# A change to a kernel

A Trainium2 kernel in raw Bass. Each change is traced through the code before it is run; then its result is given, and at the end why.

## The inputs

The reference program's inputs, by name, type and shape:

~~~text
x: float32 [64, 32, 256]
itok_B_1_198: int32 [64]
itok_B_0_6: int32 [64]
itok_Bx257_0_4111: int32 [64, 257]
itok_B_37_3939: int32 [64]
itok_B_0_3: int32 [64]
L0_cond_weights: float32 [200, 32, 32]
L0_ffn_W1: float32 [1024, 256]
L0_ffn_W2: float32 [256, 1024]
L0_ffn_W3: float32 [1024, 256]
L1_cond_W: float32 [256, 256]
L1_cond_A: float32 [8, 16, 256]
L1_cond_Bm: float32 [8, 256, 16]
L1_cond_scalings: float32 [8]
L1_ffn_gate: float32 [256, 32]
L1_ffn_gate_up_proj: float32 [32, 256, 192]
L1_ffn_down_proj: float32 [32, 96, 256]
L2_cond_Wq: float32 [256, 256]
L2_cond_Wk: float32 [128, 256]
L2_cond_Wv: float32 [128, 256]
L2_cond_Wo: float32 [256, 256]
L2_cond_q_norm_scale: float32 [32]
L2_cond_k_norm_scale: float32 [32]
L2_cond_k_blocks: float32 [4112, 4, 16, 32]
L2_cond_v_blocks: float32 [4112, 4, 16, 32]
L2_ffn_Wr: float32 [256, 1]
L2_ffn_br: float32 [1]
L2_ffn_W1: float32 [256, 1024]
L2_ffn_b1: float32 [1024]
L2_ffn_W2: float32 [1024, 256]
L2_ffn_b2: float32 [256]
L3_cond_W_base: float32 [256, 256]
L3_cond_Wt: float32 [256, 256]
L3_cond_A: float32 [4, 16, 256]
L3_cond_B_w: float32 [4, 256, 16]
L3_cond_Wp: float32 [256, 256]
L3_cond_scaling: float32 [4]
L3_ffn_gate_w: float32 [8, 256]
L3_ffn_w1: float32 [8, 352, 256]
L3_ffn_w2: float32 [8, 256, 176]
L3_ffn_shared_gate_up_w: float32 [1408, 256]
L3_ffn_shared_down_w: float32 [256, 704]
L3_ffn_shared_gate_w: float32 [1, 256]
~~~

## The kernel

This version passes the check below. Parts that the changes do not touch are left out, as marked.

~~~python
from contextlib import ExitStack
import numpy as np
import concourse.bass as bass
from concourse import mybir
ALU = mybir.AluOpType
ACT = mybir.ActivationFunctionType
F32 = mybir.dt.float32
BF16 = mybir.dt.bfloat16
FR = mybir.dt.float32r
I32 = mybir.dt.int32
X = mybir.AxisListType.X
P = 128
B, S, D = 64, 32, 256
T = B * S
KD = D // P
NT = T // P
CH = 512
NCH = T // CH
TPC = CH // P
BPT, BPC = P // S, CH // S
H0 = 1024
E1, K1, F1 = 32, 4, 96
E3, K3, F3, FS = 8, 2, 176, 704
R = 16
G, GS, HD = 4, 2, 32
BLOCK, WINDOW, NBLK, NROWS = 16, 128, 257, 4112
WB = WINDOW // BLOCK + S // BLOCK + 1
WK = WB * BLOCK
NEWB = S // BLOCK + 1
SEGS = NEWB * B
WG = 8
WGR = WG * WB
ROW = BLOCK * 2 * G * HD
KW = G * HD
SEL = 4
H2 = 1024
EPS = 1e-6
FAR = float(2 ** 17)
MASKED = -1e30
def pieces(total):
    return [min(P, total - a) for a in range(0, total, P)]
class Moe:
    def __init__(self, experts, chosen, shared, rank, total, step0, chunk0, acc0, piece0, split_down, high0):
        self.E, self.K, self.Z = experts, chosen, rank
        self.EW = experts + shared
        self.RW = self.EW + self.EW % 2
        self.shared = shared
        self.total = total
        self.widths = pieces(total)
        self.M = len(self.widths)
        self.step0, self.chunk0, self.acc0, self.piece0 = step0, chunk0, acc0, piece0
        self.split_down, self.high0 = split_down, high0
        self.links = 18 if shared else 16
M0 = H0 // P
SLOTS = 3
# ... lines 56 to 59 left out
TAIL_LINKS = 17
O_CREDIT = 16
MAGIC = 1.5 * 2 ** 23
TWO_PI_HI = 6.28125
TWO_PI_LO = float(2 * np.pi - 6.28125)
def constants():
# ... lines 66 to 72 left out
    seg_j, seg_b = np.repeat(np.arange(NEWB), B), np.tile(np.arange(B), NEWB)
    c = np.arange(WK)
    sel_t, sel_b = np.repeat(np.arange(TPC), BPT * SEL), np.tile(np.repeat(np.arange(BPT), SEL), TPC)
    def rows(x):
        return np.broadcast_to(np.asarray(x, np.float32).reshape(1, -1), (P, np.size(x)))
    late = {
# ... lines 79 to 87 left out
        "rank": rows(np.tile(np.arange(SEL), TPC * BPT)),
# ... lines 89 to 103 left out
    def sels(L, owner):
        x = np.zeros((P, L.M * P), np.float32)
        for j in range(3):
            x[j * L.EW + owner, np.arange(L.total)] = 1
        return x
# ... lines 109 to 115 left out
    def pack(d):
        at, out, o = {}, [], 0
        for name, x in d.items():
            x = np.asarray(x, np.float32).reshape(P, -1)
            at[name] = (o, x.shape[1])
            o += x.shape[1]
            out.append(x)
        return at, np.ascontiguousarray(np.concatenate(out, axis=1))
    return pack(late), pack(first), pack(cast)
class Chain:
    def __init__(self, eng, sem, base=0):
        self.eng, self.sem, self.base, self.n = eng, sem, base, 0
    def link(self, ins):
        self.n += 1
        ins.then_inc(self.sem, 1)
        self.eng.wait_ge(self.sem, self.base + self.n)
def build(nc, a):
    (late_at, _), (first_at, _), (cast_at, _) = constants()
    with ExitStack() as ctx:
        base = {}
        def sb(name, shape, dt=F32):
            base[name] = -(-nc.sbuf_base // 32) * 32
            return ctx.enter_context(nc.sbuf_tensor(name, shape, dt))
        def rounded(name, host, word, shape):
            assert word % 8 == 0
            return nc.alloc_sbuf_tensor_at(name, [P] + shape, FR, offset=base[host] + 4 * word).ap()
        def sem(name):
            return ctx.enter_context(nc.semaphore(name))
        ps = ctx.enter_context(nc.psum_tensor("ps", [P, 8, 512], F32))
        newblk = nc.dram_tensor("newblk", (SEGS, ROW), F32).ap()
        tab_d = nc.dram_tensor("tab_d", (B, WB), F32).ap()
        dest_d = nc.dram_tensor("dest_d", (B, NEWB * BLOCK), F32).ap()
        tok_d = nc.dram_tensor("tok_d", (B, S), I32).ap()
# ... lines 149 to 152 left out
        l1_gate = big[:, 0:KD * N1].rearrange("p (k n) -> p k n", k=KD)
        l1_up = big[:, KD * N1:2 * KD * N1].rearrange("p (k n) -> p k n", k=KD)
        l3_gate = big[:, 0:KD * N3].rearrange("p (k n) -> p k n", k=KD)
        l3_up = big[:, KD * N3:2 * KD * N3].rearrange("p (k n) -> p k n", k=KD)
        l3_down = big[:, 2 * KD * N3:].rearrange("p (m n) -> p m n", n=D)
        stage = big[:, 0:2 * ROW].rearrange("p (j n) -> p j n", j=2)
        rest = big[:, 2 * ROW:]
        early = sb("early", [P, 12288])
# ... lines 161 to 182 left out
        F = {n: mid[:, 3072 + o:3072 + o + w] for n, (o, w) in first_at.items()}
# ... lines 184 to 186 left out
        wqkv = mid[:, 0:1024].rearrange("p (k n) -> p k n", k=KD)
# ... lines 188 to 195 left out
        l1_gateh, l1_gatel = rounded("l1_gateh", "early", 0, [KD, N1]), rounded("l1_gatel", "big", 0, [KD, N1])
        l1_uph = [rounded("l1_uph0", "yT", 0, [N1]), rounded("l1_uph1", "mid", 0, [N1])]
        l1_upl = rounded("l1_upl", "big", KD * N1, [KD, N1])
        l3_gateh, l3_gatel = rounded("l3_gateh", "early", 0, [KD, N3]), rounded("l3_gatel", "big", 0, [KD, N3])
        l3_uph, l3_upl = rounded("l3_uph", "early", KD * N3, [KD, N3]), rounded("l3_upl", "big", KD * N3, [KD, N3])
        l3_down2 = [rounded("l3_downh", "mid", 0, [L3.M, D]), rounded("l3_downl", "big", 2 * KD * N3, [L3.M, D])]
        late = sb("late", [P, sum(w for _, w in late_at.values())])
        C = {n: late[:, o:o + w] for n, (o, w) in late_at.items()}
# ... lines 204 to 218 left out
        work = sb("work", [P, 2560])
        silu = work[:, 0:1536].rearrange("p (s n) -> p s n", s=SLOTS)
        hid = [work[:, 1536:2048], work[:, 2048:2560], mid[:, 4096:4608]]
        hidh = [rounded("hidh0", "work", 1536, [CH]), rounded("hidh1", "work", 2048, [CH]),
                rounded("hidh2", "mid", 4096, [CH])]
        hidh3 = hidh[0:2] + [rounded("hidh3", "yT", 1024, [CH])]
        hidl = rounded("hidl", "mid", 4608, [SLOTS, CH])
        prod = work[:, 2048:2560]
        wdiag = work[:, 0:2048].rearrange("p (i n) -> p i n", n=P)
        raw3 = work[:, 0:1280].rearrange("p (k n) -> p k n", k=KD)
        ycur = sb("ycur", [P, KD, CH])
        yhigh = rounded("yhigh", "ycur", 0, [KD, CH])
        ylow1 = rounded("ylow1", "mid", 3072, [KD, CH])
        ylow3 = rounded("ylow3", "yT", 0, [KD, CH])
        routerh = sb("routerh", [P, KD * L1.EW], FR)
        routerl = sb("routerl", [P, KD * L1.EW], FR)
# ... lines 235 to 247 left out
        awt = sb("awt", [P, KD, 64])
        wpb = sb("wpb", [64, D])
# ... lines 250 to 279 left out
        names = ("late cast x xrows cond w0 w2 small1 big1 down1 ints first small2 small2b l2w raw3 big3 sel3 kvt "
# ... lines 281 to 283 left out
                 "chain1 chain3 chain2 prep amask tabst tabld destst destld tokst tokld seggot segst rowps "
                 "rowsb trig angles fold folds foldg xs_ready qkv_ready squared ssq_ready root_ready v_ready "
                 "normed gained rot_ready roped qps_ready qsb_ready scattered ropesteps qklinks "
                 "curidx curidx2 gold0 gold1 gnew0 gnew1 shuf0 shuf1 kt_ps kt_sb qbd_ready s_ps nb_ready p_ready rr_ready pn_ready "
                 "pt_ps pt_sb o_ps o_sb qzero ytok_ps ytok_sb ldiag_ready lrow_ps lex_ready lexe_ready "
                 "pick_ready fx_ps fx_sb pwt_ps pwt_sb h_ps h_sb outl_ps outl_sb fin_ready fint_ps fint_sb s_out "
                 "stdlinks mlinks qkv_end passed ylow_ready hfull_ready hhigh_ready w0h w0l downh1 w1h w1l w3h w3l wqkv gu_done routed3 rowused masked keys").split()
        s = {n: sem(n) for n in names}
        def split_matmul(out, weights, rows, start, stop):
            (wh, wl), (xh, xl) = weights, rows
            for n, (w, x) in enumerate(((wh, xh), (wh, xl), (wl, xh))):
                last = nc.tensor.matmul(out, w, x, start=start and n == 0,
                                        stop=stop and n == 2)
            return last
        def pe_gate_up(m, w, gate, up, ylow=ylow1):
            cols = slice(m * P, m * P + w)
            for bank, weights in ((m % 2, gate), (2 + m % 2, up)):
                for k in range(KD):
                    last = split_matmul(ps[0:w, bank, :], [x[:, cols] for x in weights[k]],
                                        (yhigh[:, k, :], ylow[:, k, :]), k == 0, k == KD - 1)
            last.then_inc(s["gu_ready"], 1)
        def pe_down(pe, m, w, down, split, step, last_m, high=hidh):
            pe.wait_ge(s["hid_ready"], step + m + 1)
            for d in range(KD):
                cols = slice(d * P, (d + 1) * P)
                if not split:
                    last = nc.tensor.matmul(ps[:, 6 + d, :], down[0:w, m, cols], hid[m % SLOTS][0:w, :],
                                            start=(m == 0), stop=(m == last_m))
                else:
                    last = split_matmul(ps[:, 6 + d, :], [x[0:w, m, cols] for x in down],
                                        (high[m % SLOTS][0:w, :], hidl[0:w, m % SLOTS, :]), m == 0, m == last_m)
            if m == last_m:
                last.then_inc(s["acc_ready"], 1)
        def act_high(act, m, w, step, high=hidh):
            act.wait_ge(s["hfull_ready"], step + m + 1)
            nc.scalar.activation(high[m % SLOTS][0:w, :], silu[0:w, m % SLOTS, :], ACT.Copy)\
                .then_inc(s["hhigh_ready"], 1)
        def dve_low(dve, m, w, step, high=hidh):
            dve.wait_ge(s["hhigh_ready"], step + m + 1)
            nc.vector.tensor_tensor(hidl[0:w, m % SLOTS, :], silu[0:w, m % SLOTS, :], high[m % SLOTS][0:w, :],
                                    ALU.subtract).then_inc(s["hid_ready"], 1)
        def act_silu(act, m, w, step):
            act.wait_ge(s["gu_ready"], step + m + 1)
            nc.scalar.activation(silu[0:w, m % SLOTS, :], ps[0:w, m % 2, :], ACT.Silu).then_inc(s["silu_ready"], 1)
        def dve_residual(dve, tc, acc0):
            dve.wait_ge(s["acc_ready"], tc + acc0 + 1)
            for d in range(KD):
                cols = xT[:, d, bass.ds(tc * CH, CH)]
                last = nc.vector.tensor_tensor(cols, ps[:, 6 + d, :], cols, ALU.add)
            last.then_inc(s["acc_used"], 1)
# ... lines 334 to 356 left out
            def spread(m):
                w = L.widths[m]
                nc.tensor.matmul(ps[0:w, 4 + m % 2, :], selb[0:3 * L.EW, m * P:m * P + w], partsT[0:3 * L.EW, :],
                                 start=True, stop=True).then_inc(s["w_ready"], 1)
# ... lines 361 to 385 left out
        def moe_act(act, L, tc):
            step, n = tc * L.M + L.step0, tc + L.chunk0
            act.wait_ge(s["y_ready"], n + 1)
            for d in range(KD):
                last = nc.scalar.activation(yhigh[:, d, :], ps[:, 2 + d, :], ACT.Copy)
            last.then_inc(s["ycur_ready"], 1)
            act.wait_ge(s["shifted"], n + 1)
            last = nc.scalar.activation(rt[1][:, 0:TPC * L.E], rt[0][:, 0:TPC * L.E], ACT.Exp)
            if L.shared:
                last = nc.scalar.activation(rcol[:, 3, :], rcol[:, 4, :], ACT.Exp, scale=-1.0)
            last.then_inc(s["exp_ready"], 1)
            act_silu(act, 0, L.widths[0], step)
            act_silu(act, 1, L.widths[1], step)
            act.wait_ge(s["partsT_ready"], n + 1)
            nc.scalar.activation(partsT[0:3 * L.EW, :], ps[:, 5, :].bitcast(BF16)[0:3 * L.EW, 0:CH],
                                 ACT.Copy).then_inc(s["partsT_used"], 1)
            for m in range(2, L.M):
                if L.split_down:
                    for h in range(0 if m == 2 else m - 1, m):
                        act_high(act, h, L.widths[h], tc * L.M + L.high0, hidh3)
                act_silu(act, m, L.widths[m], step)
            if L.split_down:
                act_high(act, L.M - 1, L.widths[-1], tc * L.M + L.high0, hidh3)
        def moe_dve(dve, L, li, tc, chain_sem):
# ... lines 410 to 422 left out
            E, EW = L.E, L.EW
            flat = TPC * E
            def tiles(x, e=E):
                return x[:, 0:TPC * e].rearrange("p (t e) -> p t e", t=TPC)
            def over(col, e=E):
                return col.broadcast_to([P, TPC, e])
# ... lines 429 to 431 left out
            nc.vector.sem_inc(s["passed"], 1)
# ... lines 433 to 474 left out
                    nc.vector.tensor_tensor(row, row, ps[0:w, 4 + m % 2, :], ALU.mult).then_inc(s["hfull_ready"], 1)
# ... lines 476 to 480 left out
        SC = 1.0 / 16.0
        block = ctx.enter_context(nc.Block())
        TURNED = 16 * 2 * BPT
        @block.sync
        def _(sp):
            nc.sync.sem_inc(s["shuf1"], TURNED)
# ... lines 487 to 510 left out
            sp.dma_start(rest[0:B, 4402:4450], dest_d).then_inc(s["destld"], 16)
            sp.wait_ge(s["tokst"], 1)
            sp.dma_start(tok_d, rest[0:B, 4450:4482].bitcast(I32)).then_inc(s["tokld"], 16)
            sp.wait_ge(s["tokld"], 16)
            with nc.allow_non_contiguous_dma(reason="2048 words"):
                sp.dma_start(tok_i[:, :], tok_d.rearrange("(i b) t -> (b t) i", b=BPT)).then_inc(s["tokld"], 16)
            sp.wait_ge(s["seggot"], 32)
            sp.dma_start(newblk[0:P, :], stage[:, 0, :]).then_inc(s["segst"], 16)
            sp.dma_start(newblk[P:SEGS, :], stage[0:B, 1, :]).then_inc(s["segst"], 16)
            sp.wait_ge(s["segst"], 32)
            sp.wait_ge(s["tokst"], 1)
            sp.dma_start(l1_gate, a["gate1"]).then_inc(s["big1"], 16)
            sp.dma_start(l1_up, a["up1"]).then_inc(s["big1"], 16)
            sp.wait_ge(s["acc_used"], NCH)
            sp.dma_start(l1_down, a["down1"]).then_inc(s["down1"], 16)
            sp.wait_ge(s["acc_used"], 2 * NCH)
            sp.dma_start(mid[:, 0:1024], a["l2w"][:, 0:1024]).then_inc(s["wqkv"], 16)
            k0 = first_at["key"][0]
            assert first_at["keyless"][0] == k0 + WK
            sp.dma_start(zm[:, 0:2 * WK], a["first"][:, k0:k0 + 2 * WK]).then_inc(s["keys"], 16)
            sp.dma_start(mid[:, 1024:5632], a["l2w"][:, 1024:5632]).then_inc(s["l2w"], 16)
            sp.dma_start(big[:, 0:2 * KD * N3], a["gu3"]).then_inc(s["big3"], 16)
            sp.wait_ge(s["masked"], 1)
            with sp.Fori(0, NCH) as tc:
                for t in range(TPC):
                    slot = t % 2
                    sp.wait_ge(s["gnew0" if slot == 0 else "gnew1"], (tc * 2 + t // 2 + 1) * 16)
                    nc.sync.sem_inc(s["passed"], 1)
                    sp.wait_ge(s["o_ps"], tc * BPC + (O_CREDIT - BPC + BPT * (t + 1)))
                    for q in range(BPT):
                        for h, (i0, i1) in enumerate(((0, 6), (6, WB))):
                            sp.dma_start(kv2[t][0:(i1 - i0) * BLOCK, h, q, :],
                                         kvw[slot * 64 + q * WB + i0:slot * 64 + q * WB + i1, :, :])\
                                .then_inc(s["shuf0" if slot == 0 else "shuf1"], 16)
            sp.wait_ge(s["acc_used"], 3 * NCH)
            sp.dma_start(raw3, a["raw3"]).then_inc(s["raw3"], 16)
            sp.dma_start(l3_down, a["down3"]).then_inc(s["big3"], 16)
            with sp.Fori(0, NCH) as tc:
                sp.wait_ge(s["acc_used"], tc + 3 * NCH + 1)
                sp.dma_start(a["out"][:, :, bass.ds(tc * CH, CH)], xT[:, :, bass.ds(tc * CH, CH)])\
                    .then_inc(s["s_out"], 16)
            sp.wait_ge(s["s_out"], 16 * NCH)
        @block.gpsimd
        def _(pool):
            def gather(out, src, idx, signal, **kw):
                nc.gpsimd.indirect_dma_start(
                    out=out, out_offset=None, in_=src, in_offset=bass.IndirectOffsetOnAxis(ap=idx, axis=0), **kw
                ).then_inc(signal, 16)
            nc.gpsimd.memset(work[:, 0:2048], 0.0).then_inc(s["wzero"], 1)
            pool.wait_ge(s["condx"], 1)
            for i in range(NT):
                gather(wrows[:, i, :], a["cond_w"], cond_x[:, i:i + 1], s["wrows"])
            o1, o2 = cast_at["identb"][0], cast_at["sel1"][0]
            pool.dma_start(identb[:, :], a["cast"][:, o1:o1 + P]).then_inc(s["castb"], 16)
            pool.dma_start(tselb[:, :, :], a["cast"][:, o1 + P:o2].rearrange("p (q n) -> p q n", q=BPT))\
                .then_inc(s["castb"], 16)
            pool.dma_start(selb[:, :], a["cast"][:, o2:o2 + L1.M * P]).then_inc(s["castb"], 16)
            pool.wait_ge(s["condidx"], 1)
            gather(stage[:, 0, :], a["cache"], seg_i[:, 0:1], s["seggot"])
            gather(stage[0:B, 1, :], a["cache"], seg_i[0:B, 1:2], s["seggot"])
            pool.wait_ge(s["segst"], 32)
            pool.wait_ge(s["tokld"], 32)
            for c in range(NCH):
                pool.wait_ge(s["roped"], c + 1)
                pool.wait_ge(s["v_ready"], c + 1)
                for t in range(TPC):
                    i = c * TPC + t
# ... lines 578 to 580 left out
                    ).then_inc(s["scattered"], 16)
                pool.wait_ge(s["scattered"], (c + 1) * (16 * TPC))
            pool.wait_ge(s["scattered"], 16 * NT)
            pool.wait_ge(s["qkv_end"], 1)
            nc.gpsimd.memset(Qbd, 0.0).then_inc(s["qzero"], 1)
            pool.wait_ge(s["qzero"], 1)
            o3 = cast_at["sel3"][0]
            pool.dma_start(selb[:, 0:L3.M * P], a["cast"][:, o3:o3 + L3.M * P]).then_inc(s["sel3"], 16)
            def old_blocks(t):
                slot = t % 2
                gather(early[slot * 64:slot * 64 + BPT * WB, 0:ROW], a["cache"], cur_i[0:BPT * WB, 4 + t:5 + t],
                       s["gold0" if slot == 0 else "gold1"])
            def new_blocks(tc, t):
                slot = t % 2
                pool.wait_ge(s["gold0" if slot == 0 else "gold1"], (tc * 2 + t // 2 + 1) * 16)
                nc.gpsimd.sem_inc(s["passed"], 1)
                gather(early[slot * 64:slot * 64 + BPT * WB, 0:ROW], newblk, cur_i[0:BPT * WB, 8 + t:9 + t],
                       s["gnew0" if slot == 0 else "gnew1"], bounds_check=SEGS - 1, oob_is_err=False)
            with pool.Fori(0, NCH) as tc:
                nc.gpsimd.tensor_copy(cur_i[0:BPT * WB, 4:8], win_i[:, bass.ds(tc * TPC, TPC)])
                nc.gpsimd.tensor_copy(cur_i[0:BPT * WB, 8:12], new_i[:, bass.ds(tc * TPC, TPC)])\
                    .then_inc(s["curidx2"], 1)
                pool.wait_ge(s["curidx2"], tc + 1)
                nc.gpsimd.sem_inc(s["passed"], 1)
                for t in range(TPC):
                    if t >= 1:
                        new_blocks(tc, t - 1)
                        pool.wait_ge(s["shuf0" if t % 2 == 0 else "shuf1"],
                                     (tc * 2 + t // 2) * TURNED + (TURNED if t % 2 else 0))
                        nc.gpsimd.sem_inc(s["passed"], 1)
                    old_blocks(t)
                new_blocks(tc, TPC - 1)
                pool.wait_ge(s["shuf0"], (tc * 2 + 2) * TURNED)
                pool.wait_ge(s["gnew1"], (tc * 2 + 2) * 16)
                nc.gpsimd.sem_inc(s["passed"], 1)
        @block.scalar
        def _(act):
            act.wait_ge(s["folds"], 1)
            nc.scalar.activation(sinb[:], sinb[:], ACT.Sin)
            nc.scalar.activation(cosb[:], cosb[:], ACT.Sin).then_inc(s["trig"], 1)
            for g in range(0, 8, 2):
                act.wait_ge(s["y0"], g + 1)
# ... lines 623 to 625 left out
            act.wait_ge(s["w0"], 16)
            nc.scalar.activation(l0_high, early[:, 0:4096], ACT.Copy).then_inc(s["w0h"], 1)
            act.wait_ge(s["had"], 1)
            nc.scalar.activation(l0_down2[0], ps[:, 0:4, :].rearrange("p c (m n) -> p (c m) n", n=D), ACT.Copy).then_inc(s["down0"], 1)
            with act.Fori(0, NCH) as tc:
                act.wait_ge(s["gu_done"], tc + 1)
                nc.scalar.activation(yhigh, yT[:, :, bass.ds(tc * CH, CH)], ACT.Copy).then_inc(s["ycur_ready"], 1)
                for m in range(M0 + 1):
                    if m >= 1:
                        act_high(act, m - 1, P, tc * M0)
                    if m < M0:
                        act_silu(act, m, P, tc * M0)
            act.wait_ge(s["acc_used"], NCH)
            act.wait_ge(s["big1"], 32)
            act.wait_ge(s["tokst"], 1)
            for k in range(KD):
                nc.scalar.activation(l1_gateh[:, k, :], l1_gate[:, k, :], ACT.Copy).then_inc(s["w1h"], 1)
                nc.scalar.activation(l1_uph[k], l1_up[:, k, :], ACT.Copy).then_inc(s["w1h"], 1)
            with act.Fori(0, NCH) as tc:
                moe_act(act, L1, tc)
            def rows_in(c):
                nc.scalar.activation(ycur[:, :, :], xT[:, :, c * CH:(c + 1) * CH], ACT.Copy).then_inc(s["xs_ready"], 1)
            def queries_out(c):
                act.wait_ge(s["qps_ready"], c + 1)
                nc.scalar.activation(qT[:, :, c * CH:(c + 1) * CH], ps[:, 4:6, :], ACT.Copy)\
                    .then_inc(s["qsb_ready"], 1)
            act.wait_ge(s["acc_used"], 2 * NCH)
            rows_in(0)
            for c in range(NCH):
# ... lines 655 to 657 left out
                if c >= 2:
                    act.wait_ge(s["scattered"], (c - 1) * (16 * TPC))
                nc.scalar.activation(kvrow[c % 2][:, :, KW:2 * KW], ps[:, 0:4, 384:512], ACT.Copy)\
                    .then_inc(s["v_ready"], 1)
                if c + 1 < NCH:
                    rows_in(c + 1)
                if c >= 1:
                    queries_out(c - 1)
                act.wait_ge(s["ssq_ready"], c + 1)
                nc.scalar.activation(kcol[:, 0, :], kcol[:, 1, :], ACT.Sqrt).then_inc(s["root_ready"], 1)
            queries_out(NCH - 1)
            act.wait_ge(s["qsb_ready"], NCH)
            nc.scalar.activation(rcol[:, 3, :], rcol[:, 1, :], ACT.Copy).then_inc(s["qkv_end"], 1)
            act.wait_ge(s["masked"], 1)
            def keys_out(tc, n):
                act.wait_ge(s["kt_ps"], tc * BPC + (n + 1))
                nc.scalar.activation(KTs[:, n % 2, :], ps[:, n % 2, 0:WK], ACT.Copy).then_inc(s["kt_sb"], 1)
            def exponentials(tc, n):
                act.wait_ge(s["nb_ready"], tc * BPC + (n + 1))
                for h in range(2):
                    last = nc.scalar.activation(Pex[:, n % 2, h, :], ps[:, 2 + n % 2, h * WK:(h + 1) * WK], ACT.Exp,
                                                bias=acol[:, 1, n % 2, h:h + 1], scale=SC,
                                                accum_out=acol[:, 2, n % 2, h:h + 1])
                last.then_inc(s["p_ready"], 1)
            def probs_out(tc, n):
                act.wait_ge(s["pt_ps"], tc * BPC + (n + 1))
                nc.scalar.activation(PTs[0:96, n % 2, 0, :], ps[0:96, 4 + n % 2, 0:256], ACT.Copy)
                nc.scalar.activation(PTs[0:80, n % 2, 1, :], ps[0:80, 4 + n % 2, 256:512], ACT.Copy)\
                    .then_inc(s["pt_sb"], 1)
            with act.Fori(0, NCH) as tc:
# ... lines 688 to 702 left out
                act.wait_ge(s["pwt_ps"], tc + 1)
                nc.scalar.activation(pwT[0:64, :], ps[0:64, 4, :], ACT.Copy).then_inc(s["pwt_sb"], 1)
                act.wait_ge(s["h_ps"], tc + 1)
                for m in range(H2 // P):
                    last = nc.scalar.activation(hT2[:, m, :], ps[:, 5, m * 64:(m + 1) * 64], ACT.Gelu,
                                                bias=b21[:, m:m + 1])
                last.then_inc(s["h_sb"], 1)
                act.wait_ge(s["outl_ps"], tc + 1)
                nc.scalar.activation(outl[0:64, :], ps[0:64, 0, 0:256], ACT.Copy).then_inc(s["outl_sb"], 1)
            act.wait_ge(s["fin_ready"], 1)
            nc.scalar.activation(awt[:, :, :], ps[:, 0, 0:128].rearrange("p (k n) -> p k n", k=KD), ACT.Copy)
            nc.scalar.activation(wpb[:, :], ps[0:64, 1, 0:256], ACT.Copy).then_inc(s["fint_sb"], 1)
            act.wait_ge(s["acc_used"], 3 * NCH)
            act.wait_ge(s["big3"], 16)
            for k in range(KD):
                nc.scalar.activation(l3_gateh[:, k, :], l3_gate[:, k, :], ACT.Copy).then_inc(s["w3h"], 1)
                nc.scalar.activation(l3_uph[:, k, :], l3_up[:, k, :], ACT.Copy).then_inc(s["w3h"], 1)
            act.wait_ge(s["big3"], 32)
            nc.scalar.activation(l3_down2[0], l3_down, ACT.Copy).then_inc(s["w3h"], 1)
            with act.Fori(0, NCH) as tc:
                moe_act(act, L3, tc)
        @block.vector
        def _(dve):
            ch = Chain(dve, s["chain1"])
# ... lines 727 to 785 left out
            nc.vector.sem_inc(s["rowused"], 1)
# ... lines 787 to 798 left out
            def over_o(x):
                return x.unsqueeze(1).broadcast_to([P, BLOCK, B])
# ... lines 801 to 833 left out
            nc.vector.tensor_tensor(l0_low, early[:, 0:4096], l0_high, ALU.subtract).then_inc(s["w0l"], 1)
# ... lines 835 to 838 left out
            WR = BPT * WB
# ... lines 840 to 854 left out
            ch.link(nc.vector.tensor_reduce(eqt[0:B, 0:S], toks, X, ALU.add))
            nc.vector.tensor_copy(rest[0:B, 4450:4482].bitcast(I32), eqt[0:B, 0:S]).then_inc(s["tokst"], 1)
            dve.wait_ge(s["small1"], 80)
            ch.link(nc.vector.tensor_copy(adapt_f, adapt_i))
# ... lines 859 to 862 left out
            with dve.Fori(0, NCH) as tc:
                dve.wait_ge(s["ycur_ready"], tc + 1)
                nc.vector.tensor_tensor(ylow1, yT[:, :, bass.ds(tc * CH, CH)], yhigh, ALU.subtract).then_inc(s["ylow_ready"], 1)
                for m in range(M0):
                    dve.wait_ge(s["silu_ready"], tc * M0 + (m + 1))
                    nc.vector.tensor_tensor(silu[:, m % SLOTS, :], silu[:, m % SLOTS, :], ps[:, 2 + m % 2, :], ALU.mult)\
                        .then_inc(s["hfull_ready"], 1)
                    dve_low(dve, m, P, tc * M0)
                dve_residual(dve, tc, 0)
            router = small1[:, :, D + P:]
            high, low = (x[:, 0:KD * E1].rearrange("p (k e) -> p k e", k=KD) for x in (routerh, routerl))
            ch.link(nc.vector.tensor_copy(high, router))
            nc.vector.tensor_tensor(low, router, high, ALU.subtract).then_inc(s["w1l"], 1)
            for k in range(KD):
                dve.wait_ge(s["w1h"], 2 * k + 1)
                nc.vector.tensor_tensor(l1_gatel[:, k, :], l1_gate[:, k, :], l1_gateh[:, k, :],
                                        ALU.subtract).then_inc(s["w1l"], 1)
                dve.wait_ge(s["w1h"], 2 * k + 2)
                nc.vector.tensor_tensor(l1_upl[:, k, :], l1_up[:, k, :], l1_uph[k],
                                        ALU.subtract).then_inc(s["w1l"], 1)
            with dve.Fori(0, NCH) as tc:
                moe_dve(dve, L1, 0, tc, s["stdlinks"])
                dve_residual(dve, tc, L1.acc0)
            dve.wait_ge(s["trig"], 1)
            dve.wait_ge(s["small2"], 80)
            nc.vector.tensor_scalar(gain[:, :], gain[:, :], 1.0, None, ALU.add).then_inc(s["gained"], 1)
            dve.wait_ge(s["gained"], 1)
            NH = G * GS + G
# ... lines 891 to 908 left out
                def trig(table):
                    return table[:, c * TPC:(c + 1) * TPC, :].unsqueeze(2).broadcast_to([P, TPC, NH, HD // 2])
                def temp(x):
                    return x.rearrange("p (t h d) -> p t h d", t=TPC, d=HD // 2)
# ... lines 913 to 934 left out
            def per_tile(x):
                return x[:, 0:NT].unsqueeze(2).broadcast_to([P, NT, WK])
            def per_key(x):
                return x.unsqueeze(1).broadcast_to([P, NT, WK])
# ... lines 939 to 947 left out
            def block_diagonals(tc, n):
                if n >= 4:
                    dve.wait_ge(s["s_ps"], tc * BPC + (n - 2))
                q = Qbd[:, (n // 2) % 2, :, :].rearrange("p b (g h t) -> p b g h t", g=G, h=GS)
                for g in range(G):
                    rows = slice(g * HD, (g + 1) * HD)
                    src = qT[rows, :, bass.ds(tc * CH + n * S, 2 * S)].rearrange("p h (b t) -> p b h t", b=2)
                    last = nc.vector.tensor_copy(q[rows, :, g, :, :], src)
                last.then_inc(s["qbd_ready"], 2)
            def normalise(tc, n):
                dve.wait_ge(s["rr_ready"], tc * BPC + (n + 1))
                for h in range(2):
                    last = nc.vector.tensor_scalar(Pn[:, n % 2, h, :], Pex[:, n % 2, h, :],
                                                   acol[:, 3, n % 2, h:h + 1], None, ALU.mult)
                last.then_inc(s["pn_ready"], 1)
            def maxima(tc, n):
                dve.wait_ge(s["s_ps"], tc * BPC + (n + 1))
                nc.vector.tensor_reduce(acol[:, 0, n % 2, :],
                                        ps[:, 2 + n % 2, 0:2 * WK].rearrange("p (h c) -> p h c", h=2), X, ALU.max)\
                    .then_inc(s["mlinks"], 1)
                dve.wait_ge(s["mlinks"], tc * BPC + (n + 1))
                nc.vector.tensor_scalar(acol[:, 1, n % 2, :], acol[:, 0, n % 2, :], -SC, None, ALU.mult)\
                    .then_inc(s["nb_ready"], 1)
            def sums(tc, n):
                dve.wait_ge(s["p_ready"], tc * BPC + (n + 1))
                nc.vector.reciprocal(acol[:, 3, n % 2, :], acol[:, 2, n % 2, :]).then_inc(s["rr_ready"], 1)
            def values_out(tc, n):
                dve.wait_ge(s["o_ps"], tc * BPC + (O_CREDIT + n + 1))
                nc.vector.tensor_copy(oT[:, :, n * S:(n + 1) * S],
                                      ps[:, 6 + n % 2, 0:GS * S].rearrange("p (h t) -> p h t", h=GS))\
                    .then_inc(s["o_sb"], 1)
            dve.wait_ge(s["qzero"], 1)
            with dve.Fori(0, NCH) as tc:
# ... lines 981 to 996 left out
                def r3(x):
                    return x[:, 0:P].rearrange("p (t e) -> p t e", t=TPC)
                def const(x):
                    return x.unsqueeze(1).broadcast_to([P, TPC, S])
                def over(x, n=S):
                    return x.unsqueeze(2).broadcast_to([P, TPC, n])
# ... lines 1003 to 1005 left out
                nc.vector.sem_inc(s["passed"], 1)
# ... lines 1007 to 1017 left out
                ch.link(nc.vector.tensor_tensor(r3(rt[4]), r3(rt[3]), const(C["before"]), ALU.mult))
                ch.link(nc.vector.tensor_tensor(r3(rt[3]), r3(rt[4]), r3(rt[2]), ALU.add))
                ch.link(nc.vector.tensor_reduce(lcol[:, 3, :], r3(rt[3]), X, ALU.add))
                NP = TPC * BPT * SEL
# ... lines 1022 to 1034 left out
                dve_residual(dve, tc, 2 * NCH)
            router = small3[:, :, D:]
            high, low = (x[:, 0:KD * L3.RW].rearrange("p (k e) -> p k e", k=KD) for x in (routerh, routerl))
            nc.vector.tensor_copy(high, router).then_inc(s["routed3"], 1)
            dve.wait_ge(s["routed3"], 1)
            nc.vector.tensor_tensor(low, router, high, ALU.subtract).then_inc(s["w3l"], 1)
            split = [x for k in range(KD) for x in ((l3_gatel[:, k, :], l3_gate[:, k, :], l3_gateh[:, k, :]),
                                                    (l3_upl[:, k, :], l3_up[:, k, :], l3_uph[:, k, :]))]
            for i, (low, full, high) in enumerate(split + [(l3_down2[1], l3_down, l3_down2[0])]):
                dve.wait_ge(s["w3h"], i + 1)
                nc.vector.tensor_tensor(low, full, high, ALU.subtract).then_inc(s["w3l"], 1)
            with dve.Fori(0, NCH) as tc:
                moe_dve(dve, L3, 1, tc, s["chain3"])
                dve_residual(dve, tc, L3.acc0)
        @block.tensor
        def _(pe):
            nc.tensor.sem_inc(s["o_ps"], O_CREDIT)
            pe.wait_ge(s["rowps"], 1)
            nc.tensor.matmul(ps[:, 7, 0:256], C["ones"][0:B, :], diag4[0:B, :, :], start=True, stop=True)\
                .then_inc(s["rowsb"], 1)
            pe.wait_ge(s["rowused"], 1)
            pe.wait_ge(s["xrows"], 16)
            pe.wait_ge(s["wdiag"], 1)
# ... lines 1058 to 1070 left out
            nc.tensor.sem_inc(s["gu_done"], 1)
# ... lines 1072 to 1078 left out
                        nc.tensor.sem_inc(s["gu_done"], 1)
# ... lines 1080 to 1088 left out
            with pe.Fori(0, NCH) as tc:
                moe_pe(pe, L1, tc, small1[:, :, 0:D], small1[:, :, D:D + P], b1s,
                       [(l1_gateh[:, k, :], l1_gatel[:, k, :]) for k in range(KD)],
                       [(l1_uph[k], l1_upl[:, k, :]) for k in range(KD)], l1_down)
            pe.wait_ge(s["wqkv"], 16)
            def projections(c):
                pe.wait_ge(s["xs_ready"], c + 1)
                if c >= 1:
                    pe.wait_ge(s["qklinks"], (c - 1) * 6 + 3)
                for t in range(TPC):
                    for k in range(KD):
                        last = nc.tensor.matmul(ps[:, t, :], ycur[:, k, t * P:(t + 1) * P], wqkv[:, k, :],
                                                start=(k == 0), stop=(k == KD - 1))
                last.then_inc(s["qkv_ready"], 1)
            def queries(c):
                pe.wait_ge(s["roped"], c + 1)
                for t in range(TPC):
                    for h in range(GS):
                        last = nc.tensor.transpose(
                            ps[:, 4 + h, t * P:(t + 1) * P],
                            qkn[c % 2].rearrange("p (t n) -> p t n", t=TPC)[:, t, h * P:(h + 1) * P], ident)
                last.then_inc(s["qps_ready"], 1)
            projections(0)
            for c in range(NCH):
                if c + 1 < NCH:
                    projections(c + 1)
                queries(c)
            pe.wait_ge(s["qsb_ready"], NCH)
            pe.wait_ge(s["l2w"], 16)
            pe.wait_ge(s["masked"], 1)
            def keys(tc, n):
                t, q = n // BPT, n % BPT
                if q == 0:
                    pe.wait_ge(s["shuf0" if t % 2 == 0 else "shuf1"], (tc * 2 + t // 2 + 1) * TURNED + (TURNED if t % 2 else 0))
                nc.tensor.transpose(ps[:, n % 2, 0:96], kv2[t][0:96, 0, q, 0:KW], ident[0:96, 0:96])
                nc.tensor.transpose(ps[:, n % 2, 96:WK], kv2[t][0:80, 1, q, 0:KW], ident[0:80, 0:80])\
                    .then_inc(s["kt_ps"], 1)
            def scores(tc, n):
                pe.wait_ge(s["kt_sb"], tc * BPC + (n + 1))
                pe.wait_ge(s["qbd_ready"], tc * BPC + (n + 1))
                for h in range(2):
                    out = ps[:, 2 + n % 2, h * WK:(h + 1) * WK]
                    nc.tensor.matmul(out, Qbd[:, (n // 2) % 2, n % 2, h * P:(h + 1) * P], KTs[:, n % 2, :], start=True, stop=False)
                    last = nc.tensor.matmul(out, tselb[:, n % BPT, :],
                                            maskb[:, bass.ds(tc * (TPC * WK) + (n // BPT) * WK, WK)],
                                            start=False, stop=True)
                last.then_inc(s["s_ps"], 1)
            def probs(tc, n):
                pe.wait_ge(s["pn_ready"], tc * BPC + (n + 1))
                bank = ps[:, 4 + n % 2, :]
                for h in range(2):
                    nc.tensor.transpose(bank[0:96, h * P:(h + 1) * P], Pn[:, n % 2, h, 0:96], ident)
                for h in range(2):
                    last = nc.tensor.transpose(bank[0:80, 256 + h * P:256 + (h + 1) * P], Pn[:, n % 2, h, 96:WK],
                                               ident)
                last.then_inc(s["pt_ps"], 1)
            def values(tc, n):
                t, q = n // BPT, n % BPT
                pe.wait_ge(s["pt_sb"], tc * BPC + (n + 1))
                if n >= 2:
                    pe.wait_ge(s["o_sb"], tc * BPC + (n - 1))
                for g in range(G):
                    for h, r in ((0, 96), (1, 80)):
                        last = nc.tensor.matmul(ps[g * HD:(g + 1) * HD, 6 + n % 2, 0:GS * S],
                                                kv2[t][0:r, h, q, KW + g * HD:KW + (g + 1) * HD],
                                                PTs[0:r, n % 2, h, g * GS * S:(g + 1) * GS * S],
                                                start=(h == 0), stop=(h == 1))
                last.then_inc(s["o_ps"], 1)
            with pe.Fori(0, NCH) as tc:
# ... lines 1158 to 1181 left out
                NP = TPC * BPT * SEL
# ... lines 1183 to 1202 left out
                pe.wait_ge(s["pwt_sb"], tc + 1)
                for d in range(KD):
                    last = nc.tensor.matmul(ps[:, 6 + d, :], outl[0:NP, d * P:(d + 1) * P], pwT[0:NP, :],
                                            start=False, stop=True)
                last.then_inc(s["acc_ready"], 1)
                pe.wait_ge(s["acc_used"], tc + 2 * NCH + 1)
            pe.wait_ge(s["raw3"], 16)
            aT, wt, bn, wpT = raw3[:, :, 0:64], raw3[:, :, 64:320], raw3[:, :, 320:384], raw3[:, :, 384:640]
            for i in range(KD):
                for k in range(KD):
                    nc.tensor.matmul(ps[:, 0, i * 64:(i + 1) * 64], wt[:, k, i * P:(i + 1) * P], aT[:, k, :],
                                     start=(k == 0), stop=(k == KD - 1))
            for k in range(KD):
                last = nc.tensor.matmul(ps[0:64, 1, 0:D], bn[:, k, :], wpT[:, k, :], start=(k == 0),
                                        stop=(k == KD - 1))
            last.then_inc(s["fin_ready"], 1)
            pe.wait_ge(s["fint_sb"], 1)
            pe.wait_ge(s["w3l"], 2 + 2 * KD)
            pe.wait_ge(s["sel3"], 16)
            with pe.Fori(0, NCH) as tc:
                moe_pe(pe, L3, tc, small3[:, :, 0:D], awt, wpb,
                       [(l3_gateh[:, k, :], l3_gatel[:, k, :]) for k in range(KD)],
                       [(l3_uph[:, k, :], l3_upl[:, k, :]) for k in range(KD)], l3_down2)
def kernel(**inputs):
# ... lines 1227 to 1231 left out
    def fold(w):
        return w.reshape(KD, P, -1).transpose(1, 0, 2)
    def tokens(x):
        return _np.repeat(x, S).reshape(NT, P).T
# ... lines 1236 to 1242 left out
    down3 = _np.concatenate([v["L3_ffn_w2"].transpose(0, 2, 1).reshape(E3 * F3, D), v["L3_ffn_shared_down_w"].T,
                             _np.zeros((L3.M * P - N3, D), _np.float32)])
    scal1 = _np.repeat(v["L1_cond_scalings"], R)
    scal3 = _np.tile(_np.repeat(v["L3_cond_scaling"], R), 2)
# ... lines 1247 to 1249 left out
    arrays = {
        "cond": tokens(v["itok_B_1_198"]),
        "kv": _np.concatenate([tokens(kvlen), _np.tile(kvlen, 2)[:, None]], axis=1),
# ... lines 1253 to 1285 left out
    arrays["gain"] = _np.broadcast_to(_np.concatenate([_np.tile(arrays.pop("gq"), G * GS),
                                                       _np.tile(arrays.pop("gk"), G)])[None], (P, 384))
    nc = _bacc.Bacc("TRN2", target_bir_lowering=False, num_devices=1)
    sent, a = {}, {}
    for name, x in arrays.items():
        x = _np.ascontiguousarray(x)
        sent[f"in_{name}"] = x
        a[name] = nc.dram_tensor(f"in_{name}", x.shape, _mybir.dt.from_np(x.dtype), kind="ExternalInput").ap()
    a["out"] = nc.dram_tensor("out_x", (P, KD, T), _mybir.dt.float32, kind="ExternalOutput").ap()
# ... lines 1295 to 1299 left out
~~~

## The check

Each version is built for the chip and then run in the instruction-level simulator with its race detector on. The run must end, and the outputs must be finite and agree with the reference within bounds. A version can fail by a data race, a semaphore race, a deadlock, NaN or inf, wrong values, a read of memory that it has not written, or a refusal by the build. The simulator fills memory that was never written with NaN and refuses most reads of bytes that still belong to an earlier tile.

## Change 1, to the kernel above

~~~diff
--- before.py
+++ after.py
@@ -225,7 +225,7 @@
         hidl = rounded("hidl", "mid", 4608, [SLOTS, CH])
         prod = work[:, 2048:2560]
         wdiag = work[:, 0:2048].rearrange("p (i n) -> p i n", n=P)
-        raw3 = work[:, 0:1280].rearrange("p (k n) -> p k n", k=KD)
+        raw3 = early[:, ROW:ROW + 1280].rearrange("p (k n) -> p k n", k=KD)
         ycur = sb("ycur", [P, KD, CH])
         yhigh = rounded("yhigh", "ycur", 0, [KD, CH])
         ylow1 = rounded("ylow1", "mid", 3072, [KD, CH])
@@ -287,7 +287,7 @@
                  "curidx curidx2 gold0 gold1 gnew0 gnew1 shuf0 shuf1 kt_ps kt_sb qbd_ready s_ps nb_ready p_ready rr_ready pn_ready "
                  "pt_ps pt_sb o_ps o_sb qzero ytok_ps ytok_sb ldiag_ready lrow_ps lex_ready lexe_ready "
                  "pick_ready fx_ps fx_sb pwt_ps pwt_sb h_ps h_sb outl_ps outl_sb fin_ready fint_ps fint_sb s_out "
-                 "stdlinks mlinks qkv_end passed ylow_ready hfull_ready hhigh_ready w0h w0l downh1 w1h w1l w3h w3l wqkv gu_done routed3 rowused masked keys").split()
+                 "stdlinks mlinks qkv_end passed ylow_ready hfull_ready hhigh_ready w0h w0l downh1 w1h w1l w3h w3l wqkv gu_done routed3 rowused masked keys poolhigh").split()
         s = {n: sem(n) for n in names}
         def split_matmul(out, weights, rows, start, stop):
             (wh, wl), (xh, xl) = weights, rows
@@ -525,6 +525,7 @@
             sp.dma_start(l1_down, a["down1"]).then_inc(s["down1"], 16)
             sp.wait_ge(s["acc_used"], 2 * NCH)
             sp.dma_start(mid[:, 0:1024], a["l2w"][:, 0:1024]).then_inc(s["wqkv"], 16)
+            sp.dma_start(raw3, a["raw3"]).then_inc(s["raw3"], 16)
             k0 = first_at["key"][0]
             assert first_at["keyless"][0] == k0 + WK
             sp.dma_start(zm[:, 0:2 * WK], a["first"][:, k0:k0 + 2 * WK]).then_inc(s["keys"], 16)
@@ -542,8 +543,7 @@
                             sp.dma_start(kv2[t][0:(i1 - i0) * BLOCK, h, q, :],
                                          kvw[slot * 64 + q * WB + i0:slot * 64 + q * WB + i1, :, :])\
                                 .then_inc(s["shuf0" if slot == 0 else "shuf1"], 16)
-            sp.wait_ge(s["acc_used"], 3 * NCH)
-            sp.dma_start(raw3, a["raw3"]).then_inc(s["raw3"], 16)
+            sp.wait_ge(s["o_ps"], O_CREDIT + B)
             sp.dma_start(l3_down, a["down3"]).then_inc(s["big3"], 16)
             with sp.Fori(0, NCH) as tc:
                 sp.wait_ge(s["acc_used"], tc + 3 * NCH + 1)
@@ -568,6 +568,11 @@
             pool.wait_ge(s["condidx"], 1)
             gather(stage[:, 0, :], a["cache"], seg_i[:, 0:1], s["seggot"])
             gather(stage[0:B, 1, :], a["cache"], seg_i[0:B, 1:2], s["seggot"])
+            pool.wait_ge(s["big1"], 32)
+            pool.wait_ge(s["tokst"], 1)
+            nc.gpsimd.tensor_copy(l1_uph[1], l1_up[:, 1, :]).then_inc(s["poolhigh"], 1)
+            pool.wait_ge(s["poolhigh"], 1)
+            nc.gpsimd.tensor_tensor(l1_upl[:, 1, :], l1_up[:, 1, :], l1_uph[1], ALU.subtract).then_inc(s["w1l"], 1)
             pool.wait_ge(s["segst"], 32)
             pool.wait_ge(s["tokld"], 32)
             for c in range(NCH):
@@ -613,6 +618,16 @@
                 pool.wait_ge(s["shuf0"], (tc * 2 + 2) * TURNED)
                 pool.wait_ge(s["gnew1"], (tc * 2 + 2) * 16)
                 nc.gpsimd.sem_inc(s["passed"], 1)
+            pool.wait_ge(s["big3"], 16)
+            pool.wait_ge(s["shuf1"], (2 * NCH + 1) * TURNED)
+            pool.wait_ge(s["shuf0"], 2 * NCH * TURNED)
+            for i, (low, full, high) in enumerate(((l3_gatel[:, 0, :], l3_gate[:, 0, :], l3_gateh[:, 0, :]),
+                                                   (l3_gatel[:, 1, :], l3_gate[:, 1, :], l3_gateh[:, 1, :]),
+                                                   (l3_upl[:, 0, :], l3_up[:, 0, :], l3_uph[:, 0, :]))):
+                pool.wait_ge(s["o_ps"], O_CREDIT + B - BPC + BPT * (2 if i == 2 else 1))
+                nc.gpsimd.tensor_copy(high, full).then_inc(s["poolhigh"], 1)
+                pool.wait_ge(s["poolhigh"], i + 2)
+                nc.gpsimd.tensor_tensor(low, full, high, ALU.subtract).then_inc(s["w3l"], 1)
         @block.scalar
         def _(act):
             act.wait_ge(s["folds"], 1)
@@ -638,9 +653,9 @@
             act.wait_ge(s["acc_used"], NCH)
             act.wait_ge(s["big1"], 32)
             act.wait_ge(s["tokst"], 1)
-            for k in range(KD):
-                nc.scalar.activation(l1_gateh[:, k, :], l1_gate[:, k, :], ACT.Copy).then_inc(s["w1h"], 1)
-                nc.scalar.activation(l1_uph[k], l1_up[:, k, :], ACT.Copy).then_inc(s["w1h"], 1)
+            nc.scalar.activation(l1_gateh[:, 0, :], l1_gate[:, 0, :], ACT.Copy).then_inc(s["w1h"], 1)
+            nc.scalar.activation(l1_uph[0], l1_up[:, 0, :], ACT.Copy).then_inc(s["w1h"], 1)
+            nc.scalar.activation(l1_gateh[:, 1, :], l1_gate[:, 1, :], ACT.Copy).then_inc(s["w1h"], 1)
             with act.Fori(0, NCH) as tc:
                 moe_act(act, L1, tc)
             def rows_in(c):
@@ -661,6 +676,10 @@
                     .then_inc(s["v_ready"], 1)
                 if c + 1 < NCH:
                     rows_in(c + 1)
+                if c == 0:
+                    act.wait_ge(s["fin_ready"], 1)
+                    nc.scalar.activation(awt[:, :, :], ps[:, 6, 0:128].rearrange("p (k n) -> p k n", k=KD), ACT.Copy)
+                    nc.scalar.activation(wpb[:, :], ps[0:64, 7, 0:256], ACT.Copy).then_inc(s["fint_sb"], 1)
                 if c >= 1:
                     queries_out(c - 1)
                 act.wait_ge(s["ssq_ready"], c + 1)
@@ -709,14 +728,8 @@
                 last.then_inc(s["h_sb"], 1)
                 act.wait_ge(s["outl_ps"], tc + 1)
                 nc.scalar.activation(outl[0:64, :], ps[0:64, 0, 0:256], ACT.Copy).then_inc(s["outl_sb"], 1)
-            act.wait_ge(s["fin_ready"], 1)
-            nc.scalar.activation(awt[:, :, :], ps[:, 0, 0:128].rearrange("p (k n) -> p k n", k=KD), ACT.Copy)
-            nc.scalar.activation(wpb[:, :], ps[0:64, 1, 0:256], ACT.Copy).then_inc(s["fint_sb"], 1)
             act.wait_ge(s["acc_used"], 3 * NCH)
-            act.wait_ge(s["big3"], 16)
-            for k in range(KD):
-                nc.scalar.activation(l3_gateh[:, k, :], l3_gate[:, k, :], ACT.Copy).then_inc(s["w3h"], 1)
-                nc.scalar.activation(l3_uph[:, k, :], l3_up[:, k, :], ACT.Copy).then_inc(s["w3h"], 1)
+            nc.scalar.activation(l3_uph[:, 1, :], l3_up[:, 1, :], ACT.Copy).then_inc(s["w3h"], 1)
             act.wait_ge(s["big3"], 32)
             nc.scalar.activation(l3_down2[0], l3_down, ACT.Copy).then_inc(s["w3h"], 1)
             with act.Fori(0, NCH) as tc:
@@ -873,13 +886,11 @@
             high, low = (x[:, 0:KD * E1].rearrange("p (k e) -> p k e", k=KD) for x in (routerh, routerl))
             ch.link(nc.vector.tensor_copy(high, router))
             nc.vector.tensor_tensor(low, router, high, ALU.subtract).then_inc(s["w1l"], 1)
-            for k in range(KD):
-                dve.wait_ge(s["w1h"], 2 * k + 1)
-                nc.vector.tensor_tensor(l1_gatel[:, k, :], l1_gate[:, k, :], l1_gateh[:, k, :],
-                                        ALU.subtract).then_inc(s["w1l"], 1)
-                dve.wait_ge(s["w1h"], 2 * k + 2)
-                nc.vector.tensor_tensor(l1_upl[:, k, :], l1_up[:, k, :], l1_uph[k],
-                                        ALU.subtract).then_inc(s["w1l"], 1)
+            for i, (low, full, high) in enumerate(((l1_gatel[:, 0, :], l1_gate[:, 0, :], l1_gateh[:, 0, :]),
+                                                   (l1_upl[:, 0, :], l1_up[:, 0, :], l1_uph[0]),
+                                                   (l1_gatel[:, 1, :], l1_gate[:, 1, :], l1_gateh[:, 1, :]))):
+                dve.wait_ge(s["w1h"], i + 1)
+                nc.vector.tensor_tensor(low, full, high, ALU.subtract).then_inc(s["w1l"], 1)
             with dve.Fori(0, NCH) as tc:
                 moe_dve(dve, L1, 0, tc, s["stdlinks"])
                 dve_residual(dve, tc, L1.acc0)
@@ -1038,9 +1049,8 @@
             nc.vector.tensor_copy(high, router).then_inc(s["routed3"], 1)
             dve.wait_ge(s["routed3"], 1)
             nc.vector.tensor_tensor(low, router, high, ALU.subtract).then_inc(s["w3l"], 1)
-            split = [x for k in range(KD) for x in ((l3_gatel[:, k, :], l3_gate[:, k, :], l3_gateh[:, k, :]),
-                                                    (l3_upl[:, k, :], l3_up[:, k, :], l3_uph[:, k, :]))]
-            for i, (low, full, high) in enumerate(split + [(l3_down2[1], l3_down, l3_down2[0])]):
+            for i, (low, full, high) in enumerate(((l3_upl[:, 1, :], l3_up[:, 1, :], l3_uph[:, 1, :]),
+                                                   (l3_down2[1], l3_down, l3_down2[0]))):
                 dve.wait_ge(s["w3h"], i + 1)
                 nc.vector.tensor_tensor(low, full, high, ALU.subtract).then_inc(s["w3l"], 1)
             with dve.Fori(0, NCH) as tc:
@@ -1109,11 +1119,22 @@
                             qkn[c % 2].rearrange("p (t n) -> p t n", t=TPC)[:, t, h * P:(h + 1) * P], ident)
                 last.then_inc(s["qps_ready"], 1)
             projections(0)
+            pe.wait_ge(s["raw3"], 16)
+            aT, wt, bn, wpT = raw3[:, :, 0:64], raw3[:, :, 64:320], raw3[:, :, 320:384], raw3[:, :, 384:640]
+            for i in range(KD):
+                for k in range(KD):
+                    nc.tensor.matmul(ps[:, 6, i * 64:(i + 1) * 64], wt[:, k, i * P:(i + 1) * P], aT[:, k, :],
+                                     start=(k == 0), stop=(k == KD - 1))
+            for k in range(KD):
+                last = nc.tensor.matmul(ps[0:64, 7, 0:D], bn[:, k, :], wpT[:, k, :], start=(k == 0),
+                                        stop=(k == KD - 1))
+            last.then_inc(s["fin_ready"], 1)
             for c in range(NCH):
                 if c + 1 < NCH:
                     projections(c + 1)
                 queries(c)
             pe.wait_ge(s["qsb_ready"], NCH)
+            pe.wait_ge(s["fint_sb"], 1)
             pe.wait_ge(s["l2w"], 16)
             pe.wait_ge(s["masked"], 1)
             def keys(tc, n):
@@ -1206,17 +1227,6 @@
                                             start=False, stop=True)
                 last.then_inc(s["acc_ready"], 1)
                 pe.wait_ge(s["acc_used"], tc + 2 * NCH + 1)
-            pe.wait_ge(s["raw3"], 16)
-            aT, wt, bn, wpT = raw3[:, :, 0:64], raw3[:, :, 64:320], raw3[:, :, 320:384], raw3[:, :, 384:640]
-            for i in range(KD):
-                for k in range(KD):
-                    nc.tensor.matmul(ps[:, 0, i * 64:(i + 1) * 64], wt[:, k, i * P:(i + 1) * P], aT[:, k, :],
-                                     start=(k == 0), stop=(k == KD - 1))
-            for k in range(KD):
-                last = nc.tensor.matmul(ps[0:64, 1, 0:D], bn[:, k, :], wpT[:, k, :], start=(k == 0),
-                                        stop=(k == KD - 1))
-            last.then_inc(s["fin_ready"], 1)
-            pe.wait_ge(s["fint_sb"], 1)
             pe.wait_ge(s["w3l"], 2 + 2 * KD)
             pe.wait_ge(s["sel3"], 16)
             with pe.Fori(0, NCH) as tc:
~~~

### Trace

1. Hunks in order. `raw3` moves from `work[:, 0:1280]` to `early[:, ROW:ROW + 1280]`. Semaphore `poolhigh` is new. SP loads `raw3` right after `wqkv`, and `l3_down` is gated by `o_ps` instead of `acc_used`. Pool makes `l1_uph[1]` and `l1_upl[:, 1]`, and after its L2 loop makes three L3 splits. ACT makes three L1 highs and two L3 highs; its `awt`/`wpb` copies move to `c == 0`, banks 6 and 7, and its `big3 >= 16` wait goes. DVE loses one L1 low and three L3 lows. PE's folding matmuls move behind `projections(0)` and write banks 6 and 7; its `fint_sb` wait moves before attention.

2. Numbers: T = 2048, NCH = 4, TPC = 4, BPT = 4, BPC = 16, B = 64, ROW = 16*2*4*32 = 4096, TURNED = 128, WB = 11, WK = 176. N1 is 32*96 = 3072 if it counts experts times width, and N3 is 8*176 + 704 = 2112; their definitions are left out.

3. `raw3` covers early words 4096 to 5376. Earlier tenants are the L0 weights and `l1_gateh` (0 to 6144). SP issues the load after `acc_used >= 2 * NCH`, which follows the last L1 accumulation on PE, so those reads are done. The gathers write only `0:ROW`, which stops at 4096. Do later tenants of 4096 to 5376 wait for PE's reads? PE issues the folding before `projections(1)`, and Pool's window gathers wait for `qkv_end`, behind ACT's `fin_ready` wait and `qsb_ready >= NCH`. SP's kv2 copies wait on `gnew0`/`gnew1`, hence on those gathers. The placements of qT, qkn, kvrow, kv2 and Qbd are left out, so a tenant during the projection phase cannot be excluded from the print.

4. Banks 6 and 7. Their last users are the L1 down matmuls and DVE's residual. `projections(0)` waits for `xs_ready >= 1`, which ACT signals after `acc_used >= 8`, so the residual reads ended. PE writes banks 0 to 3 and 4 to 5 in this phase; ACT reads 6 and 7 after `fin_ready`. The first later writer is `values`, behind `pe.wait_ge(s["fint_sb"], 1)`. The two column groups in bank 6 close one after another, so clearing written bits does not hurt a finished group. DVE's projection lines are partly left out.

5. Could this phase deadlock? PE at `raw3 >= 16` needs only SP, which has passed the same `acc_used` wait. ACT at `c == 0` has copied V and issued `rows_in(1)`, then waits for `fin_ready`; PE reaches it without anything later from ACT. `projections(1)` has no link wait beyond `(c - 1) * 6 + 3`, where c = 1 gives 3, DVE's work on chunk 0. Whether that needs `root_ready` or not, ACT continues once folding ends. No cycle appears. `awt` and `wpb` have their own `sb` allocations and wait untouched until L3.

6. L1 on Pool. It waits for `big1 >= 32`, both loads whole, and `tokst >= 1`. It no longer waits for `acc_used >= NCH`, unlike ACT. Destination `l1_uph[1]` is mid 0 to 3072. During L0 the printed mid users are `ylow1` at 3072 to 4096, `hidh[2]` at 4096 to 4608 and `hidl` from 4608. Those start at or beyond 3072, so there is no overlap. Where `l0_high` and `l0_down2` live is left out; early's 12288 words would hold 4096 + 4096 + 2048 + 2048 exactly, but that is only a fit. `l1_upl[:, 1]` replaces its own source at the same big words, after the high is waited for through `poolhigh >= 1`, which also meets the Trainium skill's "GPSIMD Engine Reference" warning that Pool program order does not join the Q7 cores.

7. Does Pool block setup? SP's `big1` loads need `seggot` (issued by Pool before the new wait), `tokst` and `tokld`; none needs a later Pool instruction. Pool then meets `segst` and `scattered` work later. It closes.

8. Counts. `w1l`: DVE 1 + 3, Pool 1, total 5, the old 1 + 2*KD. `w1h`: ACT 3, DVE waits 1, 2, 3 in the same order gate0, up0, gate1. `w3l`: DVE 1 + 2, Pool 3, total 6, equal to `2 + 2 * KD`. `w3h`: ACT 2, DVE waits 1 and 2 for up1 and down. `poolhigh`: 1, then i + 2 = 2, 3, 4, each after one increment. PE's `w3l` wait needs every increment, so mixed sources do not matter.

9. Pool's L3 waits. `shuf1` starts with 128 and gains 8*128, so (2*4+1)*128 = 1152 is the final value; `shuf0` ends at 1024 = 2*4*128. All reads of the gather buffers are complete. `o_ps >= 16+64-16+4 = 68` means chunk 3, n = 0 to 3 done; i = 2 needs 72, n = 4 to 7. Destinations are early 0 to 2112, 2112 to 4224 and 4224 to 6336. Are kv2[1] to kv2[3] clear of 4224, and kv2[2], kv2[3] clear of 6336? A slot pitch of 2048 from word 4096 fills early to exactly 12288 and makes both waits exact. The printed indices use 2*4*256 = 2048 words per slot, but where the slots start is not printed; another placement is conceivable and could race. The declaration is left out; this stays the chief uncertainty.

10. ACT reads `l3_up[:, 1]` after `acc_used >= 12` alone. Who observed gu3? Pool does with `big3 >= 16`, but it sends ACT nothing before the read. In the passing version ACT waited for 16 while SP could issue down3 on the same semaphore after `acc_used >= 12`. That wait was unambiguous if gu3 completion was already ordered, by queue or by an unseen wait, before the down3 increment. If by an unseen observation before `acc_used` 12, ACT inherits it. If by the queue in the checker's model, the kv2 copies follow gu3 on the same SP queue, and `keys` waits for them before attention ends. The Trainium skill's "DMA: Bandwidth & Descriptors" does not promise such completion order on silicon, so this is a weak link for the chip; under the check the passing count argues for an order. Pool's own wait of 16 has the same character.

11. SP's `o_ps >= 80` is the final value, 16 + 64. The l3_down target is big 8448 onward, after all attention values on PE. `qT`, if it is there, is read by DVE before the last scores. Tail reads of lines left out cannot be checked.

12. Legality. Pool copies and subtracts touch SBUF only, on 128 partitions, with FR outputs like DVE's lows. `high` and `full` have equal shapes [P, N]. Pool never touches PSUM, and the folding matmuls take SBUF operands starting at partition 0. No allocation grows.

13. Weighing. Counts, banks and liveness all close. A race is the leading alternative: first on the kv2 words inside early under Pool's partial waits, then on ACT's unguarded `l3_up[:, 1]`. The riskiest new access is Pool's write of `l3_uph[:, 0]` during chunk 3, closed by `pool.wait_ge(s["o_ps"], O_CREDIT + B - BPC + BPT * (2 if i == 2 else 1))` if the slots have the pitch of 2048 from word 4096. The forecast is a pass, with moderate confidence.

Verdict before the run: it passes the check (chance of passing: 63 in 100).

### Result

The version failed with a semaphore race.

~~~text
SemaphoreRace: SP (I-197) increments semaphore 116:big3 from 16 to 32 and is not ordered after Pool (I-434)'s wait for it >= 16, which can be met by SP (I-123) (incremented it to 16) and also by this update: on hardware the wait may pass after either.
~~~

## Trying a fix

Step 10 found it: I-434 is Pool's wait for `big3` >= 16, I-123 the gu3 load, I-197 the `l3_down` load reaching 32, now gated only by `o_ps`. SP must observe 16 before issuing it; ACT must again wait before reading `l3_up[:, 1]`, left unguarded by the change.

~~~diff
--- before.py
+++ after.py
@@ -545,4 +545,5 @@
                                 .then_inc(s["shuf0" if slot == 0 else "shuf1"], 16)
             sp.wait_ge(s["o_ps"], O_CREDIT + B)
+            sp.wait_ge(s["big3"], 16)
             sp.dma_start(l3_down, a["down3"]).then_inc(s["big3"], 16)
             with sp.Fori(0, NCH) as tc:
@@ -730,4 +731,5 @@
                 nc.scalar.activation(outl[0:64, :], ps[0:64, 0, 0:256], ACT.Copy).then_inc(s["outl_sb"], 1)
             act.wait_ge(s["acc_used"], 3 * NCH)
+            act.wait_ge(s["big3"], 16)
             nc.scalar.activation(l3_uph[:, 1, :], l3_up[:, 1, :], ACT.Copy).then_inc(s["w3h"], 1)
             act.wait_ge(s["big3"], 32)
~~~

SP now issues `l3_down` only after the gu3 increment, so the step to 32 is ordered after what Pool's and ACT's waits for 16 count. That makes both waits unambiguous and guards `l3_up[:, 1]`. No total changes, and the gu3 load is already issued, so no deadlock arises. The main risk is a hidden data race: the placements of `kv2` in `early` and of other tenants are left out. A pass is somewhat more likely than not. Chance of passing: 70 in 100.

The patched version passed the check.

The pass confirms that SP's wait for gu3 removes the reported race. It cures it: the issue of `l3_down` is now ordered after the increment that both waits of 16 count; the patched version was not run on a chip. Given up is any overlap of the two loads. "SP must observe 16" is too strong, since separate semaphores would do. ACT's added wait was not tested alone.

## Why change 1 failed

A wait for at least a count is safe from an increment that it did not count if that increment is ordered after the wait or after the increments that it counted. The `l3_down` load had neither: PE produces the `o_ps` counts without Pool's `big3` wait, and no printed wait completed gu3 first. SP's new wait supplies the second order.

On a chip the fault could do harm. The Trainium skill's "DMA: Bandwidth & Descriptors" says that two DMAs in flight on one semaphore can mix their per-engine increments, so a wait can pass before the first has landed.

Before the change `l3_down` shared `big3` too, behind `acc_used >= 3 * NCH`, and ACT waited for 16. No wait ordered the two increments; but ACT's wait for 16 stood behind `fin_ready`, hence behind PE's wait for `raw3`, which SP then loaded after gu3 on the same queue.

The trace in hindsight. Step 10 asked the right question, whether gu3's completion is ordered before down3's increment, and answered it from a result: "under the check the passing count argues for an order", then "Pool's own wait of 16 has the same character". But the gate of down3 had moved from `acc_used` to `o_ps`, so an order that came through the old gate need not come through the new one. Looking in SP's own code for a wait on gu3 before down3 would have shown none.

The same step suggested that later kv2 copies on SP's queue could order gu3. It offered this only as a condition on the check's model, and the report shows that these copies did not order it: `keys` waits for kv2 copies issued after gu3, and SP's `o_ps` wait follows them, yet the increment to 32 was reported as unordered.

Its other doubt was sound: ACT read `l3_up[:, 1, :]` with no printed `big3` wait ahead of it, and the patched version adds one.

Step 8 counted `w1l`, `w1h`, `w3l`, `w3h` and `poolhigh` correctly but left out `big3`, the one with two separately gated DMA increments and a wait at the lower value. Step 13's "Counts, banks and liveness all close" therefore claimed more than had been counted.

To carry over. When a change adds a wait for a partial count of a semaphore, or moves the gate of an increment that such a wait does not count, find what orders that increment after the wait, or after the increments that the wait counts, or what has already shown the waiter, before the wait, that those counted increments are complete. An earlier version's pass is not that order.
